# A change to a kernel

A Trainium2 kernel in raw Bass. Each change is traced through the code before it is run; then its result is given, and at the end why.

## The inputs

The reference program's inputs, by name, type and shape:

~~~text
x: float32 [32, 64, 256]
ctx_2048: float32 [32, 64, 256]
mask_BxS2_bf1: bool [32, 64]
L0_xattn_ln1_w: float32 [256]
L0_xattn_ln1_b: float32 [256]
L0_xattn_q_w: float32 [256, 256]
L0_xattn_q_b: float32 [256]
L0_xattn_k_w: float32 [256, 256]
L0_xattn_k_b: float32 [256]
L0_xattn_v_w: float32 [256, 256]
L0_xattn_v_b: float32 [256]
L0_xattn_cproj_w: float32 [256, 256]
L0_xattn_cproj_b: float32 [256]
L0_xattn_ln2_w: float32 [256]
L0_xattn_ln2_b: float32 [256]
L0_xattn_fc_w: float32 [256, 1024]
L0_xattn_fc_b: float32 [1024]
L0_xattn_proj_w: float32 [1024, 256]
L0_xattn_proj_b: float32 [256]
~~~

## The kernel

This version passes the check below. Parts that the changes do not touch are left out, as marked.

~~~python
from contextlib import ExitStack
import numpy as np
import concourse.bass as bass
from concourse import mybir
F32 = mybir.dt.float32
F32R = mybir.dt.float32r
BF16 = mybir.dt.bfloat16
U8 = mybir.dt.uint8
ALU = mybir.AluOpType
ACT = mybir.ActivationFunctionType
AX = mybir.AxisListType
P = 128
B, S, D, H = 32, 64, 256, 16
HD = D // H
INNER = 4 * D
N = B * S
KC = D // P
MB = INNER // P
GT = 256
TT = GT // P
G = N // GT
BG = GT // S
HP = H // 2
EPS = 1e-5
SCALE = 1.0 / float(np.sqrt(np.float32(HD)))
MASKED = -(2.0 ** 100)
PARTS = 3
N_PARTS = 2
Q_SLOTS = (0, 0, 0, 1, 1, 2)
K_SLOTS = (0, 1, 2, 0, 1, 0)
MASK_ROW = HD * len(Q_SLOTS)
SCORE_ROWS = MASK_ROW + 1
SHIFT_ROWS = SCORE_ROWS + N_PARTS
SLOTS = len(Q_SLOTS)
LOADS = SLOTS + 1
FC_CHUNKS = MB // 2
PAIR_OF_ONES = float(np.array([0x3F803F80], np.uint32).view(np.float32)[0])
COLS = {"ln1_w": 0, "ln1_b": 2, "q_b": 4, "k_b": 6, "v_b": 8, "ln2_w": 10, "ln2_b": 12, "fc_b": 14,
        "q_b0": 14 + MB, "k_b0": 16 + MB}
N_COLS = 18 + MB
TILE = 32
QUADS = P // TILE
class Group:
    def __init__(self, j, c):
        self.j, self.c = j, c
        self.slot = c % 2
    def count(self, per_group, k=0):
        const = per_group * self.c + k
        if isinstance(self.j, int):
            return 2 * per_group * self.j + const
        return self.j * (2 * per_group) + const
    def loads(self, per_load, before=0):
# ... lines 53 to 56 left out
    def stacks(self, per_group, before=0):
        return per_group * ((self.c + 1) // 2 - before)
    def start(self):
        return self.count(GT)
# ... lines 61 to 64 left out
def build(nc, x, ctx_t, mask, cols, cproj_b, proj_b, q_w0, k_w0, q_w, k_w, v_w, cproj_w, fc_w, proj_w, out):
# ... lines 66 to 69 left out
    with ExitStack() as stack:
        def sb(name, shape, dt=F32):
            return stack.enter_context(nc.sbuf_tensor(name, shape, dt))
        def psum(name, shape, dt=F32):
            return stack.enter_context(nc.psum_tensor(name, shape, dt))
        def sem(name):
            return stack.enter_context(nc.semaphore(name))
# ... lines 77 to 161 left out
        front = psum("front", [P, QUADS, 512])
        bank0 = front[:, 0, :].rearrange("p (k t) -> p k t", k=2)
        bank1 = front[:, 1, :].rearrange("p (k t) -> p k t", k=2)
        scores = front[:, 2:4, :]
        bank2 = front[:, 2, :].rearrange("p (k t) -> p k t", k=2)
# ... lines 167 to 208 left out
        bias_summed = sem("bias_summed")
        bias_ready = sem("bias_ready")
        k_made = sem("k_made")
        v_made = sem("v_made")
# ... lines 213 to 232 left out
        z2_high = sem("z2_high")
        gelued = sem("gelued")
        maxed = sem("maxed")
        n_lead = sem("n_lead")
        n_split = sem("n_split")
        hid_made = sem("hid_made")
        st2_made = sem("st2_made")
        mv2_made = sem("mv2_made")
# ... lines 241 to 246 left out
        k_left = sem("k_left")
        q_left = sem("q_left")
        recip_made = sem("recip_made")
        o_made = sem("o_made")
# ... lines 251 to 264 left out
        def ctx_parts(a):
            return (z2_hi, z2_lo) if a.c == 1 else (ctx_hi, ctx_lo)
        def in_tiles(ap):
            return ap.rearrange("p (t w) -> p t w", t=TT)
        def k_bank(a):
            return bank4 if a.c == 1 else bank0
        def q_bank(a):
            return bank5 if a.c == 1 else bank1
        def hid_bank(g, p):
            if g.c == 0:
                return bank7[:, 0, :, :].rearrange("p k t -> p (k t)") if p else bank3[:, 0, :]
            return (bank1, bank5)[p][:, 0, :]
        def late(g):
            return isinstance(g.j, int) and g.count(1) >= G - 2
        def is_last(g):
            return late(g) and g.count(1) == G - 1
        def fc_bank(g, m):
            return (bank5, bank6)[m % 2] if late(g) else (bank4, bank5)[m % 2]
        def weigh_bank(g, p):
            return front[:, 2, :].rearrange("p (w k t) -> p w k t", w=2, k=KC) if g.c == 0 and p else bank7
# ... lines 285 to 330 left out
            def second_step(a, b, c):
                load_x(Group(0, 3))
                load_ctx(Group(0, 3))
                sp.wait_ge(stacks_set[0], 16)
                stack_mask(a)
                stack_parts(a)
                store(c)
# ... lines 338 to 340 left out
            def full_step(a, b, c, ahead=True):
                if ahead:
                    load_x(Group(a.j, a.c + 1))
                    load_ctx(Group(a.j, a.c + 1))
                sp.wait_ge(shifted, a.count(4, -4))
                stack_mask(a)
                stack_parts(a)
                store(c)
# ... lines 349 to 356 left out
            def load_w(name, dst, w):
                sp.dma_start(dst[:], w.rearrange("(k p) n -> p k n", p=P)).then_inc(w_loaded[name], 16)
            def load_row(dst, v, loaded):
                sp.dma_start(dst[:], v.rearrange("(a n) -> a n", a=1).broadcast_to([P, D])).then_inc(loaded, 16)
# ... lines 361 to 381 left out
        def _(pool):
# ... lines 383 to 388 left out
            for t in (ident, ident_b):
                gp.affine_select(out=t[:], in_=t[:], compare_op=ALU.not_equal, fill=1.0, base=0,
                                 pattern=[[-1, P]], channel_multiplier=1).then_inc(idents_ready, 1)
            def rest_of_ctx(a):
                pool.wait_ge(ctx_loaded[a.slot], a.loads(16))
                pool.wait_ge(ctx_high, a.count(1, 1))
                hi, lo = ctx_parts(a)
                gp.tensor_tensor(lo[:], ctx_in[a.slot][:], hi[:].bitcast(F32), ALU.subtract).then_inc(ctx_split, 1)
            def scale_1(a):
                pool.wait_ge(var1_made, a.count(1, 1))
                wait(pool, z_made, a.count(1))
                gp.tensor_tensor(rs1[:], ve1[:], power[:], ALU.pow).then_inc(rs1_made, 1)
            def x_and_bias(a):
                pool.wait_ge(x_loaded[a.c % 3], 16 * (a.c // 3 + 1))
                pool.wait_ge(bias_ready, 2)
                wait(pool, hid_made, a.count(2, -2))
                gp.tensor_tensor(xb[a.slot][:], x_in[a.c % 3][:],
                                 c_bias[:].unsqueeze(1).broadcast_to([P, TT, D]), ALU.add).then_inc(xb_made, 1)
            def rest_of_w(name):
                pool.wait_ge(w_high[name], 1)
                gp.tensor_tensor(w_lo[name][:], w_raw[name][:], w_hi[name][:].bitcast(F32),
                                 ALU.subtract).then_inc(w_split[name], 1)
            def rest_of_proj(i):
                pool.wait_ge(w_high["proj"], i + 1)
                half = slice(MB // 2 * i, MB // 2 * i + MB // 2)
                gp.tensor_tensor(proj_lo[:, half, :], proj_raw[:, half, :], proj_hi[:, half, :].bitcast(F32),
                                 ALU.subtract).then_inc(w_split["proj"], 1)
            def third_k(a):
                third(a, "k", k_second, k_third)
            def third_q(a):
                third(a, "q", q_second, q_third)
            def first_step(c, b):
                for n in n0_parts:
                    gp.memset(n[:], 0.0)
                for bd in v_bd:
                    gp.memset(bd[:], 0.0).then_inc(v_zeroed, 1)
                pool.wait_ge(idents_ready, 2)
                pool.wait_ge(v_zeroed, 2)
                for n in n0_parts:
                    gp.memset(n[:, :, 2 * 2 * KC:2 * 2 * KC + 1], 1.0).then_inc(n0_set, 1)
                scale_1(c)
                pool.wait_ge(mask0_loaded, 16)
                gp.tensor_scalar(mask0[:], mask0_u8[:], 1.0, -MASKED, ALU.subtract, ALU.mult).then_inc(mask0_made, 1)
                pool.wait_ge(mask0_made, 1)
                pool.wait_ge(tables_made, 3)
                for w in range(2):
                    gp.tensor_scalar(sel[:, 0, :, w, :], mask0[:].rearrange("p (b k) -> p b k", k=S),
                                     row_of[:, 4 * KC:4 * KC + 1], pair_of[:, w:w + 1], ALU.mult,
                                     ALU.add).then_inc(sel_made, 1)
                rest_of_w("v")
                scale_1(b)
                rest_of_w("k")
                rest_of_ctx(b)
                rest_of_w("c")
                x_and_bias(c)
                rest_of_o(c, 0)
                rest_of_o(c, 1)
                row_scale(c, 0)
                third_k(b)
                row_scale(c, 1)
                third_q(b)
                rest_of_ctx(Group(0, 2))
                rest_of_proj(0)
            def second_step(a, b, c):
                scale_1(a)
                rest_of_proj(1)
                keep_hidden(c, 0)
                keep_hidden(c, 1)
                x_and_bias(b)
                third_k(a)
                third_q(a)
                x_and_bias(a)
                scale_1(Group(0, 3))
                rest_of_o(b, 0)
                rest_of_ctx(Group(0, 3))
                rest_of_o(b, 1)
                row_scale(b, 0)
                row_scale(b, 1)
            def full_step(a, b, c, ahead=True):
                third_k(a)
                third_q(a)
                keep_hidden(c, 0)
                keep_hidden(c, 1)
                x_and_bias(a)
                if ahead:
                    scale_1(Group(a.j, a.c + 1))
                rest_of_o(b, 0)
                if ahead:
                    rest_of_ctx(Group(a.j, a.c + 1))
                rest_of_o(b, 1)
                row_scale(b, 0)
                row_scale(b, 1)
            def last_attention(b, c):
                pool.wait_ge(z2_made, c.count(2, 2))
                keep_hidden(c, 0)
                keep_hidden(c, 1)
                rest_of_o(b, 0)
                rest_of_o(b, 1)
                row_scale(b, 0)
                row_scale(b, 1)
            def last_mlp(c):
                pool.wait_ge(z2_made, c.count(2, 2))
                keep_hidden(c, 0)
                keep_hidden(c, 1)
            def third(g, n, second, made):
                pool.wait_ge(second, g.count(1))
                wait(pool, stacked[g.slot], g.stacks(16 * LOADS, before=1))
                gp.tensor_tensor(part[n, 2][g.slot][:], rest[n][:], part[n, 1][g.slot][:],
                                 ALU.subtract).then_inc(made, 1)
            def row_scale(g, p):
                pool.wait_ge(var2_made, g.count(2, p + 1))
                gp.tensor_tensor(rs2[:, p:p + 1], ve2[:, p:p + 1], power[:, 0:1], ALU.pow).then_inc(rs2_made, 1)
            def keep_hidden(g, p):
                pool.wait_ge(hid_made, g.count(2, p + 1))
                if p == 0:
                    wait(pool, y_made, g.count(1, -1))
                pool.wait_ge(pb_loaded, 16)
                gp.tensor_tensor(hb[g.slot][:, p, :], hid[:, p, :], pb_rows[:], ALU.add).then_inc(hb_made, 1)
            def rest_of_o(g, p):
                pool.wait_ge(o_high, g.count(2, p + 1))
                wait(pool, projected, g.count(2, p))
                gp.tensor_tensor(o_lo[:], o[:], o_hi[:].bitcast(F32), ALU.subtract).then_inc(o_split, 1)
            run_steps(pool, first_step, second_step, full_step, last_attention, last_mlp)
        @block.scalar
        def _(act):
            sc = nc.scalar
            def fetch_table(func):
                sc.activation(table_scratch[:], one_rows[0:1, 0:1], func)
            def lead(g, n, made, bank, bias, first):
                act.wait_ge(made, g.count(1, 1))
                wait(act, stacked[g.slot], g.stacks(16 * LOADS, before=1))
                for m in range(KC):
                    last = sc.activation(part[n, 0][g.slot][:, :, m, :], in_tiles(bank[:, m, :]), ACT.Identity,
                                         bias=bias[:, m:m + 1])
                last.then_inc(first, 1)
            def second(g, n, left, made):
                act.wait_ge(left, g.count(1))
                sc.copy(part[n, 1][g.slot][:], rest[n][:]).then_inc(made, 1)
            def keep_maxima(g, p):
                act.wait_ge(n_turned, g.count(2, p + 1))
                wait(act, n_stacked[p], g.count(16, -16))
                sc.copy(n_t[p][:], n_t_ps1 if g.c == 1 else n_t_ps).then_inc(n_kept, 1)
            def stack_maxima(g, p):
                act.wait_ge(n_kept, g.count(2, p + 1))
                act.dma_start(q_stack[g.slot][SCORE_ROWS:SHIFT_ROWS, :, p, :, :]
                              .rearrange("r h m w -> r h (m w)"), n_t[p][:]) \
                   .then_inc(n_stacked[p], 16)
            def exp(g, p):
                wait(act, weighed, g.count(2, p - 1))
                for s in range(2):
                    act.wait_ge(shifted, g.count(4, 2 * p + s + 1))
                    sc.activation(probs[p][:, 4 * s:4 * s + 4, :, :],
                                  scores[:, s, :].rearrange("p (h b q) -> p h b q", h=4, b=2),
                                  ACT.Exp, scale=SCALE).then_inc(exped, 1)
            def o_lead(g, p):
                act.wait_ge(o_made, g.count(2, p + 1))
                wait(act, projected, g.count(2, p))
                sc.copy(o_hi[:], o[:]).then_inc(o_high, 1)
            def chunk(g, m):
                act.wait_ge(fc_made, g.count(4, m + 1))
                for h in range(2):
                    last = sc.activation(gelu[:, 2 * m + h, :], fc_bank(g, m)[:, h, :], ACT.Gelu_apprx_tanh,
                                         bias=fc_bias[:, 2 * m + h:2 * m + h + 1])
                last.then_inc(gelued, 1)
            def high(dst, src, count):
                sc.copy(dst[:], src[:]).then_inc(count, 1)
            def high_of_ctx(a):
                act.wait_ge(ctx_loaded[a.slot], a.loads(16))
                if a.c > 1:
                    act.wait_ge(v_made, 1 if a.c == 2 else a.c)
                high(ctx_parts(a)[0], ctx_in[a.slot], ctx_high)
            def high_of_z2(c):
# ... lines 561 to 563 left out
                wait(act, fc_made, c.count(4))
                high(z2_hi, bank0, z2_high)
            def keep_v(a, zeroed=False):
                act.wait_ge(v_made, a.count(1, 1))
                if zeroed:
                    act.wait_ge(v_zeroed, 2)
                wait(act, weighed, a.count(2, -2))
                for b in range(2):
                    for par in range(2):
                        last = sc.copy(
                            v_bd[a.slot][S * par:S * par + S, :, :, par, :]
                            .rearrange("p (t b) h d -> p t b h d", b=2)[:, :, b, :, :],
                            bank6[S * b:S * b + S, :, :].rearrange("p t (h w d) -> p t h w d", w=2,
                                                                   d=HD)[:, :, :, par, :])
                last.then_inc(v_kept, 1)
            def high_of_z(a):
                act.wait_ge(z_turned, a.count(1, 1))
                wait(act, q_made, a.count(1))
                high(z_hi, q_bank(a), z_high)
            def lead_k(a):
                lead(a, "k", k_made, k_bank(a), col[:, COLS["k_b"]:COLS["k_b"] + KC], k_lead)
            def lead_q(a):
                lead(a, "q", q_made, q_bank(a), q_bias, q_lead)
            def second_k(a):
                second(a, "k", k_left, k_second)
            def second_q(a):
                second(a, "q", q_left, q_second)
            def set_stack(s):
                act.dma_start(stack_kq[s][MASK_ROW:SHIFT_ROWS].rearrange("r h s t m w -> r (h s) (t m w)"),
                              one_rows[:].unsqueeze(1).broadcast_to([SHIFT_ROWS - MASK_ROW, H, KC * GT])) \
                   .then_inc(stacks_set[s], 16)
# ... lines 595 to 598 left out
            def high_of_proj(i):
                act.wait_ge(w_loaded["proj"], 16)
                act.wait_ge(q_made, 1)
                half = slice(MB // 2 * i, MB // 2 * i + MB // 2)
                sc.copy(proj_hi[:, half, :], proj_raw[:, half, :]).then_inc(w_high["proj"], 1)
# ... lines 604 to 609 left out
            def keep_q(c):
                act.wait_ge(q_made, c.count(1, 1))
                act.wait_ge(bias_ready, 1)
                for m in range(KC):
                    last = sc.activation(q_f[:, m, :], bank1[:, m, :], ACT.Identity, bias=q_bias0[:, m:m + 1])
                last.then_inc(q_kept, 1)
            def keep_first_maxima(c, p):
                act.wait_ge(n_turned, c.count(2, p + 1))
                sc.copy(n0_t[p][:], n0_ps[p]).then_inc(n_kept, 1)
            def first_exp(c, p):
                wait(act, weighed, c.count(2, p - 1))
                for a in range(2):
                    act.wait_ge(shifted, c.count(4, 2 * p + a + 1))
                    sc.activation(probs[p][:].rearrange("p (m i) b q -> p i m (b q)", m=KC)[:, 2 * a:2 * a + 2, :, :],
                                  quads[p][:, 2 * a:2 * a + 2, :].rearrange("p i (m c) -> p i m c", m=KC),
                                  ACT.Exp, scale=SCALE).then_inc(exped, 1)
            def first_step(c, b):
                act.dma_start(ctx_in[0][:], ctx_v[:, :, 0:GT]).then_inc(ctx_loaded[0], 16)
                act.dma_start(w_raw["k0"], k_w0.rearrange("(k p) n -> p k n", p=P)).then_inc(w_loaded["k0"], 16)
                act.wait_ge(one_rows_set, 1)
                fetch_table(ACT.Exp)
                high_of_ctx(c)
                act.wait_ge(w_loaded["k0"], 16)
                high(w_hi["k0"], w_raw["k0"], w_high["k0"])
                act.wait_ge(w_loaded["q0"], 16)
                act.wait_ge(col_loaded, 16)
                scaled_high("q0", w_hi["q0"], w_raw["q0"], "ln1_w")
                high_of_z(c)
                act.wait_ge(w_loaded["v"], 16)
                high(w_hi["v"], w_raw["v"], w_high["v"])
                half_of_tables()
                keep_q(c)
                set_stack(1)
                act.wait_ge(w_loaded["k"], 16)
                high(w_hi["k"], w_raw["k"], w_high["k"])
                high_of_ctx(b)
                act.wait_ge(w_loaded["q"], 16)
                scaled_high("q", w_hi["q"], w_raw["q"], "ln1_w")
                act.wait_ge(w_loaded["c"], 16)
                high(w_hi["c"], w_raw["c"], w_high["c"])
                keep_first_maxima(c, 0)
                keep_v(c, zeroed=True)
                keep_first_maxima(c, 1)
                first_exp(c, 0)
                first_exp(c, 1)
                act.wait_ge(w_loaded["fc"], 16)
                scaled_high("fc", fc_hi, fc_raw, "ln2_w", (0,))
                high_of_z(b)
                o_lead(c, 0)
                lead_k(b)
                o_lead(c, 1)
                scaled_high("fc", fc_hi, fc_raw, "ln2_w", (1,))
                second_k(b)
                lead_q(b)
                fetch_table(ACT.Gelu_apprx_tanh)
                high_of_ctx(Group(0, 2))
                second_q(b)
                high_of_proj(0)
                keep_v(b, zeroed=True)
            def second_step(a, b, c):
                high_of_z2(c)
                set_stack(0)
                act.wait_ge(bias_ready, 3)
                chunk(c, 0)
                high_of_proj(1)
                high_of_z(a)
                chunk(c, 1)
                keep_v(a)
                chunk(c, 2)
                keep_maxima(b, 0)
                stack_maxima(b, 0)
                chunk(c, 3)
                fetch_table(ACT.Exp)
                lead_k(a)
                keep_maxima(b, 1)
                stack_maxima(b, 1)
                lead_q(a)
                second_k(a)
                second_q(a)
                exp(b, 0)
                exp(b, 1)
                o_lead(b, 0)
                high_of_ctx(Group(0, 3))
                o_lead(b, 1)
                keep_maxima(a, 0)
                stack_maxima(a, 0)
                high_of_z(Group(0, 3))
            def full_step(a, b, c, ahead=True):
                fetch_table(ACT.Exp)
                lead_k(a)
                keep_maxima(b, 1)
                stack_maxima(b, 1)
                lead_q(a)
                exp(b, 0)
                second_k(a)
                high_of_z2(c)
                second_q(a)
                exp(b, 1)
                fetch_table(ACT.Gelu_apprx_tanh)
                chunk(c, 0)
                keep_v(a)
                o_lead(b, 0)
                chunk(c, 1)
                if ahead:
                    high_of_ctx(Group(a.j, a.c + 1))
                chunk(c, 2)
                o_lead(b, 1)
                chunk(c, 3)
                keep_maxima(a, 0)
                stack_maxima(a, 0)
                if ahead:
                    high_of_z(Group(a.j, a.c + 1))
            def last_attention(b, c):
                fetch_table(ACT.Exp)
                keep_maxima(b, 1)
                stack_maxima(b, 1)
                exp(b, 0)
                high_of_z2(c)
                exp(b, 1)
                fetch_table(ACT.Gelu_apprx_tanh)
                chunk(c, 0)
                o_lead(b, 0)
                chunk(c, 1)
                chunk(c, 2)
                o_lead(b, 1)
                chunk(c, 3)
            def last_mlp(c):
                high_of_z2(c)
                for m in range(FC_CHUNKS):
                    chunk(c, m)
            run_steps(act, first_step, second_step, full_step, last_attention, last_mlp)
        @block.vector
        def _(dve):
            ve = nc.vector
            def rest_of_w(name):
                dve.wait_ge(w_high[name], 1)
                ve.tensor_tensor(w_lo[name][:], w_raw[name][:], w_hi[name][:].bitcast(F32),
                                 ALU.subtract).then_inc(w_split[name], 1)
            def rest_of_scaled(name, lo, raw, hi, scale, chunks=range(KC)):
                for k in chunks:
                    dve.wait_ge(w_high[name], k + 1)
                    ve.scalar_tensor_tensor(lo[:, k, :], raw[:, k, :],
# ... lines 752 to 767 left out
            def carry_wait():
                ve.memset(wait_carrier[:], 0.0)
            def maxima(g, p):
                dve.wait_ge(scored, g.count(2, p + 1))
                ve.reduce_max(mx[p][:], scores[:, :, :].rearrange("p s (h k) -> p (s h) k", k=S),
                              AX.X).then_inc(maxed, 1)
                dve.wait_ge(maxed, g.count(2, p + 1))
                wait(dve, n_turned, g.count(2, p - 1))
                lead, rest = [n_parts[p][:, :, k, :] for k in range(N_PARTS)]
                m = mx[p][:].rearrange("p (w i) -> p w i", w=2)
                ve.tensor_scalar(lead, m, -1.0, None, ALU.mult).then_inc(n_lead, 1)
                dve.wait_ge(n_lead, g.count(2, p + 1))
                ve.scalar_tensor_tensor(rest, m, -1.0, lead, ALU.mult, ALU.subtract).then_inc(n_split, 1)
            def hidden(g, p):
                dve.wait_ge(projected, g.count(2, p + 1))
                dve.wait_ge(xb_made, g.count(1, 1))
                wait(dve, hb_made, g.count(2, p - 1))
                ve.tensor_tensor(hid[:, p, :], hid_bank(g, p), xb[g.slot][:, p, :], ALU.add).then_inc(hid_made, 1)
                dve.wait_ge(hid_made, g.count(2, p + 1))
                ve.bn_stats(st2[:, p, :], hid[:, p, :]).then_inc(st2_made, 1)
            def variance2(g, p):
                dve.wait_ge(st2_made, g.count(2, p + 1))
                carry_wait()
                ve.bn_aggr(mv2[:, p, :], st2[:, p, :]).then_inc(mv2_made, 1)
                dve.wait_ge(mv2_made, g.count(2, p + 1))
                ve.tensor_scalar(ve2[:, p:p + 1], mv2[:, p, 1:2], EPS, None, ALU.add).then_inc(var2_made, 1)
# ... lines 794 to 798 left out
            def left(g, n, lead, bank, bias, second, rest_made):
# ... lines 800 to 804 left out
                last.then_inc(rest_made, 1)
            def outputs(g, p):
                dve.wait_ge(weighed, g.count(2, p + 1))
                wait(dve, o_made, g.count(2, p))
                ve.reciprocal(recip[:], weigh_bank(g, p)[:, 1, :, :]).then_inc(recip_made, 1)
                dve.wait_ge(recip_made, g.count(2, p + 1))
                wait(dve, o_split, g.count(2, p))
                ve.tensor_tensor(o[:], weigh_bank(g, p)[:, 0, :, :], recip[:], ALU.mult).then_inc(o_made, 1)
            def output(c):
                dve.wait_ge(mlp_made, c.count(1, 1))
                dve.wait_ge(hb_made, c.count(2, 2))
                wait(dve, stored[c.slot], c.loads(16, before=1))
                bank = bank4 if late(c) else bank6
                ve.tensor_tensor(y[c.slot][:], bank[:], hb[c.slot][:], ALU.add).then_inc(y_made, 1)
            def parts_of(g, m):
                dve.wait_ge(gelued, g.count(4, m + 1))
                wait(dve, mlp_made, g.count(1))
                ve.tensor_copy(g_hi[:, 2 * m:2 * m + 2, :], gelu[:, 2 * m:2 * m + 2, :]).then_inc(g_high, 1)
                dve.wait_ge(g_high, g.count(4, m + 1))
                ve.tensor_tensor(g_lo[:, 2 * m:2 * m + 2, :], gelu[:, 2 * m:2 * m + 2, :],
                                 g_hi[:, 2 * m:2 * m + 2, :].bitcast(F32), ALU.subtract).then_inc(g_split, 1)
            def stats1(a):
                dve.wait_ge(x_loaded[a.c % 3], 16 * (a.c // 3 + 1))
                for t in range(TT):
                    last = ve.bn_stats(st1[:, t, :], x_in[a.c % 3][:, t, :])
                last.then_inc(st1_made, 1)
            def variance1(a):
                dve.wait_ge(st1_made, a.count(1, 1))
                carry_wait()
                for t in range(TT):
                    last = ve.bn_aggr(mv1[:, t, :], st1[:, t, :])
                last.then_inc(mv1_made, 1)
                dve.wait_ge(mv1_made, a.count(1, 1))
                ve.tensor_scalar(ve1[:], mv1[:, :, 1], EPS, None, ALU.add).then_inc(var1_made, 1)
            def normal1(a):
                dve.wait_ge(rs1_made, a.count(1, 1))
                wait(dve, z_turned, a.count(1))
                for t in range(TT):
                    last = ve.tensor_scalar(z[:, t, :], x_in[a.c % 3][:, t, :], mv1[:, t, 0:1], rs1[:, t:t + 1],
                                            ALU.subtract, ALU.mult)
                last.then_inc(z_made, 1)
            def left_k(a):
                left(a, "k", k_lead, k_bank(a), col[:, COLS["k_b"]:COLS["k_b"] + KC], k_third, k_left)
            def left_q(a):
                left(a, "q", q_lead, q_bank(a), q_bias, q_third, q_left)
            def rest_of_z(a):
                dve.wait_ge(z_high, a.count(1, 1))
                wait(dve, q_made, a.count(1))
                ve.tensor_tensor(z_lo[:], q_bank(a)[:], z_hi[:].bitcast(F32), ALU.subtract).then_inc(z_split, 1)
            def rest_of_ctx(a):
                hi, lo = ctx_parts(a)
                dve.wait_ge(ctx_high, a.count(1, 1))
                ve.tensor_tensor(lo[:], ctx_in[a.slot][:], hi[:].bitcast(F32), ALU.subtract).then_inc(ctx_split, 1)
            def rest_of_z2(c):
                dve.wait_ge(z2_high, c.count(1, 1))
                wait(dve, fc_made, c.count(4))
                ve.tensor_tensor(z2_lo[:], bank0[:], z2_hi[:].bitcast(F32), ALU.subtract).then_inc(z2_split, 1)
            def first_step(c, b):
                ve.memset(ones_bd[:], 0.0).then_inc(ones_zeroed, 1)
# ... lines 864 to 871 left out
                                 ALU.add).then_inc(tables_made, 1)
                ve.tensor_reduce(even_odd[:], row_of[:].rearrange("p (w d) -> p w d", w=2), AX.X,
                                 ALU.add).then_inc(tables_made, 1)
                ve.tensor_copy(sel_ones[:], row_of[:, 4 * KC:4 * KC + 1].broadcast_to([P, S])).then_inc(tables_made, 1)
                stats1(c)
                variance1(c)
                rest_of_ctx(c)
                normal1(c)
                rest_of_w("k0")
                rest_of_scaled("q0", w_lo["q0"], w_raw["q0"], w_hi["q0"], "ln1_w")
                rest_of_z(c)
                dve.wait_ge(tables_made, 3)
                dve.wait_ge(bias_summed, 1)
                ve.tensor_tensor(q_bias0[:], bank7[:, 0, 0, 0:KC], col[:, COLS["q_b0"]:COLS["q_b0"] + KC],
                                 ALU.add).then_inc(bias_ready, 1)
                dve.wait_ge(k_made, c.count(1, 1))
                for m in range(KC):
                    for w in range(2):
                        last = ve.tensor_scalar(k_bd[:, m, :, w, :], bank0[:, m, :].rearrange("p (b k) -> p b k", k=S),
                                                col[:, COLS["k_b0"] + m:COLS["k_b0"] + m + 1], even_odd[:, w:w + 1],
                                                ALU.add, ALU.mult)
                last.then_inc(k_spread, 1)
                ve.tensor_copy(vb_rep[:], col[:, COLS["v_b"]:COLS["v_b"] + KC].unsqueeze(2)
                               .broadcast_to([P, KC, P])).then_inc(vb_repeated, 1)
                stats1(b)
                variance1(b)
                first_maxima(c, 0)
                first_maxima(c, 1)
                dve.wait_ge(bias_summed, 2)
                ve.tensor_tensor(q_bias[:], bank4[:, 0, 0:KC], col[:, COLS["q_b"]:COLS["q_b"] + KC], ALU.add)
                dve.wait_ge(cb_loaded, 16)
                ve.tensor_tensor(c_bias[:], bank4[:, 1, :], cb_rows[:], ALU.add).then_inc(bias_ready, 1)
                normal1(b)
                rest_of_scaled("q", w_lo["q"], w_raw["q"], w_hi["q"], "ln1_w")
                dve.wait_ge(mask_loaded, 16)
                ve.tensor_scalar(mask_rows[:], mask_u8[:].rearrange("g (t w) -> g t w", t=TT).unsqueeze(2)
                                 .broadcast_to([G, TT, KC, P]), 1.0, -MASKED, ALU.subtract,
                                 ALU.mult).then_inc(mask_ready, 1)
                outputs(c, 0)
                rest_of_z(b)
                outputs(c, 1)
                left_k(b)
                hidden(c, 0)
                variance2(c, 0)
                rest_of_scaled("fc", fc_lo, fc_raw, fc_hi, "ln2_w", (0,))
                hidden(c, 1)
                variance2(c, 1)
                left_q(b)
                normal2(c, 0)
                normal2(c, 1)
                rest_of_scaled("fc", fc_lo, fc_raw, fc_hi, "ln2_w", (1,))
            def second_step(a, b, c):
                dve.wait_ge(bias_summed, 3)
                ve.tensor_tensor(fc_bias[:], bank1[:, 1, 0:MB], col[:, COLS["fc_b"]:COLS["fc_b"] + MB],
                                 ALU.add).then_inc(bias_ready, 1)
                rest_of_z2(c)
                stats1(a)
                variance1(a)
                normal1(a)
                parts_of(c, 0)
                rest_of_z(a)
                parts_of(c, 1)
                maxima(b, 0)
                parts_of(c, 2)
                maxima(b, 1)
                parts_of(c, 3)
                left_k(a)
                left_q(a)
                stats1(Group(0, 3))
                variance1(Group(0, 3))
                outputs(b, 0)
                normal1(Group(0, 3))
                outputs(b, 1)
                hidden(b, 0)
                variance2(b, 0)
                maxima(a, 0)
                hidden(b, 1)
                variance2(b, 1)
                maxima(a, 1)
                rest_of_z(Group(0, 3))
                output(c)
            def full_step(a, b, c, ahead=True):
                normal2(c, 0)
                left_k(a)
                normal2(c, 1)
                left_q(a)
                rest_of_z2(c)
                if ahead:
                    stats1(Group(a.j, a.c + 1))
                    variance1(Group(a.j, a.c + 1))
                outputs(b, 0)
                parts_of(c, 0)
                if ahead:
                    normal1(Group(a.j, a.c + 1))
                outputs(b, 1)
                parts_of(c, 1)
                maxima(a, 0)
                parts_of(c, 2)
                hidden(b, 0)
                variance2(b, 0)
                parts_of(c, 3)
                maxima(a, 1)
                if ahead:
                    rest_of_z(Group(a.j, a.c + 1))
                hidden(b, 1)
                variance2(b, 1)
                if not ahead:
                    normal2(b, 0)
                    normal2(b, 1)
                output(c)
            def last_attention(b, c):
                rest_of_z2(c)
                outputs(b, 0)
                parts_of(c, 0)
                outputs(b, 1)
                parts_of(c, 1)
                hidden(b, 0)
                variance2(b, 0)
                hidden(b, 1)
                variance2(b, 1)
                parts_of(c, 2)
                normal2(b, 0)
                normal2(b, 1)
                parts_of(c, 3)
            def last_mlp(c):
                rest_of_z2(c)
                output(Group(0, c.c - 1))
                for m in range(FC_CHUNKS):
                    parts_of(c, m)
                dve.wait_ge(stored[c.slot], c.loads(16, before=1))
                for t in range(TT):
                    dve.wait_ge(mlp_made, c.count(1, 1 + t))
                    dve.wait_ge(hb_made, c.count(2, 1 + t))
                    ve.tensor_tensor(y[c.slot][:, t, :], mlp_out(c, t), hb[c.slot][:, t, :],
                                     ALU.add).then_inc(y_made, 1)
            run_steps(dve, first_step, second_step, full_step, last_attention, last_mlp)
        @block.tensor
        def _(pe):
            mm = nc.tensor.matmul
# ... lines 1011 to 1063 left out
            def turn(bank, src):
# ... lines 1065 to 1067 left out
                return last
            def score(g, p):
                if p == 0:
                    wait(pe, exped, g.count(4))
                else:
                    pe.wait_ge(maxed, g.count(2, 1))
                q, k = q_stack[g.slot], k_stack[g.slot]
                for h in range(H):
                    for b in range(2):
                        rows = slice(S * b, S * b + S)
                        last = mm(scores[S * b:S * b + S, h // 8, S * (h % 8):S * (h % 8) + S],
                                  q[0:SCORE_ROWS, h % 8, p, h // 8, rows], k[0:SCORE_ROWS, h % 8, p, h // 8, rows],
                                  start=True, stop=True,
                                  skip_group_check=True)
                last.then_inc(scored, 1)
            def turn_maxima(g, p):
                pe.wait_ge(n_split, g.count(2, p + 1))
                if p:
                    pe.wait_ge(n_kept, g.count(2, 1))
                if g.c == 1:
                    pe.wait_ge(o_made, 2)
                for m in range(KC):
                    last = mm((n_t_ps1 if g.c == 1 else n_t_ps)[:, P * m:P * m + P], n_parts[p][:, m, :, :].rearrange("p k h -> p (k h)"), ident_b[:],
                              start=(m == 0), stop=True, skip_group_check=True)
                last.then_inc(n_turned, 1)
            def shift(g, p):
                q, k = q_stack[g.slot], k_stack[g.slot]
                pe.wait_ge(n_stacked[p], g.count(16))
                if p == 0:
                    pe.wait_ge(maxed, g.count(2, 2))
                else:
                    pe.wait_ge(exped, g.count(4, 2))
                for s in range(2):
                    for i in range(4):
                        for b in range(2):
                            rows = slice(S * b, S * b + S)
                            for par in range(2):
                                h = 2 * (4 * s + i) + par
                                last = mm(scores[S * par:S * par + S, s, P * i + S * b:P * i + S * b + S],
                                          k[0:SHIFT_ROWS, h % 8, p, h // 8, rows],
                                          q[0:SHIFT_ROWS, h % 8, p, h // 8, rows],
                                          start=True, stop=True,
                                          skip_group_check=True)
                    last.then_inc(shifted, 1)
            def weigh(g, p):
                pe.wait_ge(exped, g.count(4, 2 * p + 2))
                if g.c:
                    pe.wait_ge(o_made, g.count(2, p))
                for half in range(KC):
                    for b in range(2):
                        cols_b = slice(S * b, S * b + S)
                        for kind in range(2):
                            for i in range(4):
                                hp = 4 * half + i
                                w = ones_bd[:] if kind else v_bd[g.slot][:, 2 * p + b, hp, :, :]
                                last = mm(weigh_bank(g, p)[32 * i:32 * i + 32, kind, half, cols_b],
                                          w.rearrange("p w d -> p (w d)"), probs[p][:, hp, b, :],
                                          start=True, stop=True, skip_group_check=True)
                last.then_inc(weighed, 1)
            def project(g, p, g_next):
                pe.wait_ge(o_split, g.count(2, p + 1))
                if g.c and p == 0 and g_next is not None:
                    pe.wait_ge(q_left, g_next.count(1))
                for k in range(KC):
                    last = three_pass(hid_bank(g, p), o_hi[:, k, :], o_lo[:, k, :], w_hi["c"][:, k, :],
                                      w_lo["c"][:, k, :], k == 0, k == KC - 1)
                last.then_inc(projected, 1)
            def fc_chunk(g, m):
                bank = fc_bank(g, m)
                for h in range(2):
                    cols_m = slice(P * (2 * m + h), P * (2 * m + h) + P)
                    for k in range(KC):
                        last = three_pass(bank[:, h, :], fc_hi[:, k, cols_m], fc_lo[:, k, cols_m],
                                          z2_hi[:, k, :], z2_lo[:, k, :], h == 0 and k == 0, k == KC - 1)
                last.then_inc(fc_made, 1)
            def make_k(a):
                pe.wait_ge(ctx_split, a.count(1, 1))
                wait(pe, z2_split, a.count(1, -2))
                if a.c == 2:
                    pe.wait_ge(exped, 4)
                by_feature(k_bank(a), "k" if a.c else "k0", *ctx_parts(a)).then_inc(k_made, 1)
            def make_v(a, t):
                if t == 0:
                    if 0 < a.c < 3:
                        pe.wait_ge(v_kept, a.count(1))
                    wait(pe, y_made, a.count(1, -2))
                rows = slice(P * t, P * t + P)
                hi, lo = ctx_parts(a)
                for k in range(KC):
                    last = three_pass(bank6[:, t, :], hi[:, k, rows], lo[:, k, rows],
                                      w_hi["v"][:, k, :], w_lo["v"][:, k, :], t == 0 and k == 0, k == KC - 1)
                if t == TT - 1:
                    last.then_inc(v_made, 1)
            def turn_z(a):
                pe.wait_ge(z_made, a.count(1, 1))
                if a.c == 2:
                    pe.wait_ge(exped, 4)
                elif a.c > 2:
                    pe.wait_ge(hid_made, a.count(2, -3))
                turn(q_bank(a), z).then_inc(z_turned, 1)
            def turn_z2(c):
                pe.wait_ge(z2_made, c.count(2, 2))
                turn(bank0, z2).then_inc(z2_turned, 1)
            def make_q(a):
                pe.wait_ge(z_split, a.count(1, 1))
                by_feature(q_bank(a), "q" if a.c else "q0", z_hi, z_lo).then_inc(q_made, 1)
            def column_sums(out_cols, w_name_raw, vec, blocks):
# ... lines 1175 to 1179 left out
                return last
            def keep_clock(out_ap, n):
                for _ in range(n):
                    mm(out_ap, ident_b[:], ident_b[:], start=True, stop=True, skip_group_check=True)
            def first_step(c, b):
                pe.wait_ge(idents_ready, 2)
                keep_clock(scores[:, 0, 0:P], 40)
                pe.wait_ge(col_loaded, 16)
                pe.wait_ge(w_loaded["q0"], 16)
                column_sums(bank7[:, 0, 0, 0:KC], w_raw["q0"], "ln1_b", range(KC)).then_inc(bias_summed, 1)
                turn_z(c)
                keep_clock(scores[:, 0, 0:P], 4)
                pe.wait_ge(w_split["k0"], 1)
                make_k(c)
                pe.wait_ge(w_split["q0"], KC)
                make_q(c)
                pe.wait_ge(w_split["v"], 1)
                make_v(c, 0)
                first_score(c, 0)
                first_score(c, 1)
                make_v(c, 1)
                pe.wait_ge(w_loaded["q"], 16)
                column_sums(bank4[:, 0, 0:KC], w_raw["q"], "ln1_b", range(KC))
                pe.wait_ge(w_loaded["c"], 16)
                pe.wait_ge(vb_repeated, 1)
                for k in range(KC):
                    last = mm(bank4[:, 1, :], vb_rep[:, k, :], w_raw["c"][:, k, :],
                              start=(k == 0), stop=(k == KC - 1), skip_group_check=True)
                last.then_inc(bias_summed, 1)
                turn_first_maxima(c, 0)
                first_shift(c, 0)
                turn_first_maxima(c, 1)
                first_shift(c, 1)
                pe.wait_ge(n_kept, 2)
                turn_z(b)
                pe.wait_ge(v_kept, 1)
                pe.wait_ge(ones_ready, 2)
                pe.wait_ge(bias_ready, 1)
                weigh(c, 0)
                weigh(c, 1)
                pe.wait_ge(w_split["k"], 1)
                pe.wait_ge(bias_ready, 2)
                make_k(b)
                pe.wait_ge(w_loaded["fc"], 16)
                column_sums(bank1[:, 1, 0:MB], fc_raw, "ln2_b", range(MB // 2))
                pe.wait_ge(w_split["c"], 1)
                project(c, 0, b)
                pe.wait_ge(w_split["q"], KC)
                make_q(b)
                project(c, 1, b)
                make_v(b, 0)
                make_v(b, 1)
                column_sums(bank1[:, 1, 0:MB], fc_raw, "ln2_b", range(MB // 2, MB)).then_inc(bias_summed, 1)
            def stacked_score(g):
                pe.wait_ge(stacked[g.slot], g.stacks(16 * LOADS))
                score(g, 0)
            def mlp(g, m, t):
                rows = slice(P * t, P * t + P)
                for k in (2 * m, 2 * m + 1):
                    last = three_pass(mlp_out(g, t), g_hi[:, k, rows], g_lo[:, k, rows],
                                      proj_hi[:, k, :], proj_lo[:, k, :],
                                      k == 0 and (t == 0 or is_last(g)), k == MB - 1)
                return last
            def mlp_chunks(c, chunks):
                for m in chunks:
                    pe.wait_ge(g_split, c.count(4, m + 1))
                    for t in range(TT):
                        last = mlp(c, m, t)
                return last
            def second_step(a, b, c):
                turn_z2(c)
                pe.wait_ge(z2_split, c.count(1, 1))
                pe.wait_ge(w_split["fc"], KC)
                pe.wait_ge(k_left, 1)
                fc_chunk(c, 0)
                pe.wait_ge(bias_ready, 3)
                turn_z(a)
                pe.wait_ge(q_left, 1)
                fc_chunk(c, 1)
                make_v(a, 0)
                pe.wait_ge(gelued, c.count(4, 1))
                fc_chunk(c, 2)
                pe.wait_ge(stacks_set[1], 16)
                pe.wait_ge(hid_made, 1)
                stacked_score(b)
                make_v(a, 1)
                make_k(a)
                score(b, 1)
                turn_maxima(b, 0)
                pe.wait_ge(gelued, c.count(4, 2))
                fc_chunk(c, 3)
                turn_maxima(b, 1)
                make_q(a)
                pe.wait_ge(v_kept, a.count(1, 1))
                pe.wait_ge(w_split["proj"], 2)
                mlp_chunks(c, (0,))
                shift(b, 0)
                mlp_chunks(c, (1,))
                shift(b, 1)
                mlp_chunks(c, (2,))
                weigh(b, 0)
                mlp_chunks(c, (3,)).then_inc(mlp_made, 1)
                weigh(b, 1)
                project(b, 0, a)
                pe.wait_ge(stacks_set[0], 16)
                stacked_score(a)
                project(b, 1, a)
                turn_maxima(a, 0)
                score(a, 1)
                turn_z(Group(0, 3))
            def full_step(a, b, c, ahead=True):
                make_k(a)
                turn_maxima(b, 1)
                make_q(a)
                shift(b, 0)
                make_v(a, 0)
                pe.wait_ge(k_left, a.count(1))
                turn_z2(c)
                make_v(a, 1)
                shift(b, 1)
                pe.wait_ge(z2_split, c.count(1, 1))
                fc_chunk(c, 0)
                weigh(b, 0)
                pe.wait_ge(hid_made, c.count(2, 2))
                fc_chunk(c, 1)
                pe.wait_ge(gelued, c.count(4, 1))
                fc_chunk(c, 2)
                weigh(b, 1)
                pe.wait_ge(gelued, c.count(4, 2))
                fc_chunk(c, 3)
                project(b, 0, a)
                pe.wait_ge(v_kept, a.count(1, 1))
                mlp_chunks(c, (0,))
                stacked_score(a)
                mlp_chunks(c, (1,))
                pe.wait_ge(gelued, c.count(4, 4))
                project(b, 1, a)
                turn_maxima(a, 0)
                score(a, 1)
                mlp_chunks(c, (2,))
                if ahead:
                    turn_z(Group(a.j, a.c + 1))
                mlp_chunks(c, (3,)).then_inc(mlp_made, 1)
            def last_attention(b, c):
                turn_maxima(b, 1)
                shift(b, 0)
                keep_clock(bank7[:, 0, 0, :], 20)
                turn_z2(c)
                weigh(b, 0)
                shift(b, 1)
                pe.wait_ge(z2_split, c.count(1, 1))
                fc_chunk(c, 0)
                pe.wait_ge(y_made, c.count(1))
                fc_chunk(c, 1)
                weigh(b, 1)
                pe.wait_ge(gelued, c.count(4, 1))
                fc_chunk(c, 2)
                pe.wait_ge(gelued, c.count(4, 2))
                fc_chunk(c, 3)
                project(b, 0, None)
                mlp_chunks(c, (0,))
                pe.wait_ge(gelued, c.count(4, 3))
                project(b, 1, None)
                mlp_chunks(c, (1, 2))
                turn_z2(b)
                mlp_chunks(c, (3,)).then_inc(mlp_made, 1)
            def last_mlp(c):
                pe.wait_ge(z2_split, c.count(1, 1))
                for m in range(FC_CHUNKS):
                    if m >= 2:
                        pe.wait_ge(gelued, c.count(4, m - 1))
                    fc_chunk(c, m)
                pe.wait_ge(y_made, c.count(1))
                for t in range(TT):
# ... lines 1354 to 1358 left out
_INS = ("x", "ctx_t", "mask", "cols", "cproj_b", "proj_b", "q_w0", "k_w0", "q_w", "k_w", "v_w", "cproj_w", "fc_w", "proj_w")
def kernel(**inputs):
    import concourse.bacc as bacc
    from concourse.bass_utils import run_bass_kernel_spmd
    def by_partition(name):
        return np.asarray(inputs["L0_xattn_" + name]).reshape(-1, P).T
    def head_minor(w):
        halves = w.reshape(*w.shape[:-1], KC, P // HD, HD)
        return np.swapaxes(halves, -1, -2).reshape(w.shape)
# ... lines 1368 to 1382 left out
    args = [nc.dram_tensor(f"in_{n}", a.shape, mybir.dt.from_np(a.dtype), kind="ExternalInput").ap()
            for n, a in arrays.items()]
    out = nc.dram_tensor("out", (N, D), F32, kind="ExternalOutput").ap()
# ... lines 1386 to 1389 left out
~~~

## The check

Each version is built for the chip and then run in the instruction-level simulator with its race detector on. The run must end, and the outputs must be finite and agree with the reference within bounds. A version can fail by a data race, a semaphore race, a deadlock, NaN or inf, wrong values, a read of memory that it has not written, or a refusal by the build. The simulator fills memory that was never written with NaN and refuses most reads of bytes that still belong to an earlier tile.

## Change 1, to the kernel above

~~~diff
--- before.py
+++ after.py
@@ -671,24 +671,24 @@
                 set_stack(0)
                 act.wait_ge(bias_ready, 3)
                 chunk(c, 0)
+                chunk(c, 1)
+                high_of_z(a)
                 high_of_proj(1)
-                high_of_z(a)
-                chunk(c, 1)
                 keep_v(a)
-                chunk(c, 2)
                 keep_maxima(b, 0)
                 stack_maxima(b, 0)
+                chunk(c, 2)
+                keep_maxima(b, 1)
+                stack_maxima(b, 1)
+                lead_k(a)
                 chunk(c, 3)
                 fetch_table(ACT.Exp)
-                lead_k(a)
-                keep_maxima(b, 1)
-                stack_maxima(b, 1)
+                exp(b, 0)
                 lead_q(a)
+                exp(b, 1)
                 second_k(a)
+                o_lead(b, 0)
                 second_q(a)
-                exp(b, 0)
-                exp(b, 1)
-                o_lead(b, 0)
                 high_of_ctx(Group(0, 3))
                 o_lead(b, 1)
                 keep_maxima(a, 0)
@@ -929,19 +929,19 @@
                 variance1(a)
                 normal1(a)
                 parts_of(c, 0)
+                maxima(b, 0)
                 rest_of_z(a)
+                maxima(b, 1)
                 parts_of(c, 1)
-                maxima(b, 0)
+                left_k(a)
                 parts_of(c, 2)
-                maxima(b, 1)
                 parts_of(c, 3)
-                left_k(a)
-                left_q(a)
                 stats1(Group(0, 3))
                 variance1(Group(0, 3))
+                left_q(a)
                 outputs(b, 0)
+                outputs(b, 1)
                 normal1(Group(0, 3))
-                outputs(b, 1)
                 hidden(b, 0)
                 variance2(b, 0)
                 maxima(a, 0)
@@ -1247,24 +1247,27 @@
                         last = mlp(c, m, t)
                 return last
             def second_step(a, b, c):
+                keep_clock(bank0[:, 0, 0:P], 24)
                 turn_z2(c)
+                keep_clock(bank1[:, 0, 0:P], 36)
                 pe.wait_ge(z2_split, c.count(1, 1))
                 pe.wait_ge(w_split["fc"], KC)
                 pe.wait_ge(k_left, 1)
                 fc_chunk(c, 0)
-                pe.wait_ge(bias_ready, 3)
-                turn_z(a)
                 pe.wait_ge(q_left, 1)
                 fc_chunk(c, 1)
-                make_v(a, 0)
-                pe.wait_ge(gelued, c.count(4, 1))
-                fc_chunk(c, 2)
+                pe.wait_ge(bias_ready, 3)
+                pe.wait_ge(hid_made, 2)
+                turn_z(a)
                 pe.wait_ge(stacks_set[1], 16)
                 pe.wait_ge(hid_made, 1)
                 stacked_score(b)
+                make_v(a, 0)
                 make_v(a, 1)
+                score(b, 1)
+                pe.wait_ge(gelued, c.count(4, 1))
+                fc_chunk(c, 2)
                 make_k(a)
-                score(b, 1)
                 turn_maxima(b, 0)
                 pe.wait_ge(gelued, c.count(4, 2))
                 fc_chunk(c, 3)
@@ -1272,14 +1275,14 @@
                 make_q(a)
                 pe.wait_ge(v_kept, a.count(1, 1))
                 pe.wait_ge(w_split["proj"], 2)
+                shift(b, 0)
                 mlp_chunks(c, (0,))
-                shift(b, 0)
+                shift(b, 1)
                 mlp_chunks(c, (1,))
-                shift(b, 1)
+                weigh(b, 0)
                 mlp_chunks(c, (2,))
-                weigh(b, 0)
+                weigh(b, 1)
                 mlp_chunks(c, (3,)).then_inc(mlp_made, 1)
-                weigh(b, 1)
                 project(b, 0, a)
                 pe.wait_ge(stacks_set[0], 16)
                 stacked_score(a)
~~~

### Trace

1. The hunks in order. Here c = Group(0,0), b = Group(0,1), a = Group(0,2), from the counts and first_step's use of Group(0,2); run_steps is left out.
   - Scalar `second_step`: `chunk(c, 1)`, `high_of_z(a)`, `high_of_proj(1)`, both `keep_maxima(b, ·)`, `lead_k(a)`, `exp(b, ·)` and `o_lead(b, 0)` move (`gelued`, `z_high`, `w_high`, `n_kept`, `k_lead`, `exped`, `o_high`).
   - Vector: `maxima(b, ·)`, `left_k(a)`, `left_q(a)` and `outputs(b, 1)` move (scores, bank0, bank1, bank7).
   - Tensor: `keep_clock` on bank0 (24) and on bank1 (36); `turn_z(a)` after `fc_chunk(c, 1)` with an added `hid_made` wait; scores before `make_v`; `make_k(a)` later.
   - Tensor tail: shifts and weighs each move ahead of an MLP chunk.

2. Can `keep_clock(bank0[:, 0, 0:P], 24)` hit a reader? bank0 held c's keys, read by the `k_spread` block, and k_bank(b) is bank4. `weigh(c, 1)` already made PE wait `exped >= 4`. The vector reads feeding `k_spread` precede `bias_ready` 2 in vector order, and PE waited on that before `make_k(b)`. Matmuls land in issue order, so `turn_z2(c)` overwrites the filler. No reader remains there.

3. `keep_clock(bank1[:, 0, 0:P], 36)` writes columns 0..127 of `front[:, 1, :]`. The view has k=2 and t=256, so `bank1[:, 1, 0:MB]` is columns 256..263 of the same 2 KiB bank. `first_step` ends with `column_sums(bank1[:, 1, 0:MB], ...)...then_inc(bias_summed, 1)`, making it 3. Vector `second_step` starts with `dve.wait_ge(bias_summed, 3)` and `ve.tensor_tensor(fc_bias[:], bank1[:, 1, 0:MB], ...)`, then `bias_ready` 3. Does PE know that read is finished?

4. PE waits before this filler: `turn_z2(c)` has `z2_made >= 2`. Vector issues `normal2(c, 1)`, then `rest_of_scaled("fc", ..., (1,))`, then the fc_bias read; `z2_made` counts the normal2 work by its name and use (that body is left out). The wait therefore does not cover the later read. `pe.wait_ge(bias_ready, 3)` now stands after `fc_chunk(c, 1)`, behind the filler. The old first bank1 write, `turn_z(a)`, stood behind that wait; the new one does not.

5. Are disjoint columns enough? The Trainium skill's PSUM page says two engines on one bank and quadrant at once collide, even at disjoint columns, with wrong reads possible. Both accesses span all 128 partitions. By the TensorE page, 36 matmuls of 128 columns take roughly 2 µs warm, beginning after the short transpose. The vector read comes after one scaled residual of 1024 columns, so overlap is quite likely, and no semaphore excludes it.

6. Does the new scalar order deadlock? PE issues chunks 0 and 1, `turn_z(a)` and the scores; `maxima(b, 0)` needs only `parts_of(c, 0)` first, then `score(b, 1)` gets `maxed >= 3`. `chunk(c, 2)` needs `fc_made` 3, which needs `gelued` 1. `keep_maxima(b, 1)` needs `n_turned` 4; PE reaches it after `fc_chunk(c, 3)` with `gelued` 2, from chunk 1. `n_kept` 3 comes after `keep_v(a)`, whose `v_made` 3 is issued earlier. This portion advances.

7. `exp(b, 0)` needs `shifted` 5 and 6; `shift(b, 0)` needs `n_stacked` 32 on its semaphore and `maxed` 4, then follows `make_q(a)` and `w_split["proj"]` 2. Scalar has already made `w_high` 2. `shift(b, 1)` gets `exped` 6 before `lead_q(a)`. `mlp_chunks(c, (2,))` needs `parts_of(c, 2)` behind `left_k(a)`, whose `k_lead` preceded chunk 3.

8. `weigh(b, 1)` needs `o_made` 3 and `exped` 8. `outputs(b, 0)` follows `left_q(a)`, served by `lead_q(a)`. `outputs(b, 1)` needs `o_split` 3: pool first runs `third_k(a)`, `third_q(a)`, `x_and_bias(a)`, `scale_1(Group(0, 3))`; `second_q` follows `o_lead(b, 0)`, and `var1_made` 4 was issued before the outputs. No cycle.

9. Overwrites: `turn_z(a)` in bank1 now has `bias_ready` 3. `score(b, 0)` has `hid_made`, after `outputs(c, 1)` read front bank 2. `make_k(a)` on bank0 has `z2_split` 1. `weigh(b, 1)` on bank7 has `o_made` 3. MLP into bank6 (mlp_out is left out) has `v_kept` 3. Each has its guard on PE.

10. The remaining fault is the filler in bank1 against the fc_bias read. Values of columns 256..263 are not written, so a checker looking only at bytes would miss it; one that treats a bank as the unit reports it. Forecast: a data race by PSUM bank conflict, met at the start of `second_step`.

Verdict before the run: it fails with a data race (chance of passing: 24 in 100).

### Result

The version failed with a data race.

~~~text
PsumBankConflict: PSUM bank conflict (core 0): PE WRITE(front) and the earlier DVE READ(front) both use PSUM bank 1, partitions 0-31, and nothing orders them: the earlier instruction is DVE instruction #69 and engine PE is only synchronized with DVE instructions through #67.
Prior Instruction I-1171 : DVE TensorTensor wait:S[bias_summed]>=3 out=[dt.float32@fc_bias_set:[[8, 128], [1, 8]]] in=[dt.float32@front_set+768:[[2048, 128], [1, 8]], dt.float32@col_set+14:[[26, 128], [1, 8]]] op=AluOpType.add  update:S[bias_ready]++1
Current Instruction I-2338 :  PE Matmult out=[dt.float32@front_set+512:[[2048, 128], [1, 128]]] in=[dt.bfloat16@ident_b_set:[[128, 128], [1, 128]], dt.bfloat16@ident_b_set:[[128, 128], [1, 128]]] start_tensor_calc=True stop_tensor_calc=True tile_size=(128, 128) tile_position=(0, 0) 
~~~

## Trying a fix

Steps 3 and 4 found this: PE instruction I-2338 is the 128-column filler at `front_set+512`; DVE read I-1171 (#69) takes `front_set+768`, while PE knows DVE only through #67. The filler needs `bias_ready` 3 first, so that wait moves ahead; the bank0 filler needs no change.

~~~diff
--- before.py
+++ after.py
@@ -1250,4 +1250,5 @@
                 keep_clock(bank0[:, 0, 0:P], 24)
                 turn_z2(c)
+                pe.wait_ge(bias_ready, 3)
                 keep_clock(bank1[:, 0, 0:P], 36)
                 pe.wait_ge(z2_split, c.count(1, 1))
@@ -1257,5 +1258,4 @@
                 pe.wait_ge(q_left, 1)
                 fc_chunk(c, 1)
-                pe.wait_ge(bias_ready, 3)
                 pe.wait_ge(hid_made, 2)
                 turn_z(a)
~~~

The count of 3 comes from the `fc_bias` read itself, so every later bank1 write follows it, `turn_z(a)` included. That read needs `bias_summed` 3 and first-step work only, nothing behind the filler, so no cycle arises. The moved scores, shifts and weighs appear guarded. What remains is a second bank conflict in views that are left out, such as `n_t_ps1`, which the first stop could have hidden. Chance of passing: 84 in 100.

The patched version passed the check.

The pass confirms that waiting for `bias_ready` 3 before the bank1 filler removes the conflict, and that no further fault shows in the simulator; the patched version was not run on a chip. The patch cures the fault. It gives up running this filler before or beside the `fc_bias` read, while the new orders stay. Sending the filler to another bank whose readers PE has already waited for is another place to mend.

## Why change 1 failed

The deciding rule is in the Trainium skill's PSUM page and in the message: two engines may not touch one bank and quadrant at once, even in disjoint columns. Before the change, the first bank1 write of `second_step` was `turn_z(a)`, which stood behind `pe.wait_ge(bias_ready, 3)`. A chip would be harmed when the two accesses overlap: error status 1004 and possibly a wrong `fc_bias`. Whether they overlap there was not tested.

The trace in hindsight. The forecast was right, with the right cause. Steps 3 and 4 decided it. Step 7 is false in "`n_stacked` 32": `shift(b, 0)` waits for `g.count(16)`, which is 16 for Group(0,1). Step 1 is false in "scores before `make_v`": only `stacked_score(b)` moves before `make_v(a, 0)`, while `score(b, 1)` still stands after `make_v(a, 1)`.

The message settles that the wait in `turn_z2(c)` does not reach the read. The first run stopped too early to test steps 6 to 9. The patched version keeps the orders they examine and passed, so it bears out that they neither deadlock nor race in the simulator. Step 4 inferred `z2_made` without the body of `normal2`, and step 5 took the length of the scaled residual from a partly left-out helper.

To carry over. When filler matmuls are added to a PSUM bank, look for every other engine's access to any column of that bank in the 32-partition quadrants that the filler writes, and check that semaphores order each one before or after the filler; for an access that comes first, PE must have waited before the first filler. A wait that stood before the old first write does not cover a new, earlier one placed ahead of that wait.
